# A change to a kernel

A Trainium2 kernel in raw Bass. Each change is traced through the code before it is run; then its result is given, and at the end why.

## The inputs

From the reference program:

~~~python
kernel_name = 'mk_adj_resnorm_d4_adj_r2_0249e4'
~~~

The reference program's inputs, by name, type and shape:

~~~text
x: float32 [8, 1024, 128]
adj: float32 [1024, 1024]
L0_gnn_weight: float32 [128, 128]
L0_gnn_bias: float32 [128]
L1_gnn_q: float32 [128, 128]
L1_gnn_k: float32 [128, 128]
L1_gnn_v: float32 [128, 128]
L2_gnn_g_w: float32 [257]
L2_gnn_g_b: float32 []
L2_gnn_weight: float32 [128, 128]
L2_gnn_bias: float32 [128]
L3_gnn_weight: float32 [3, 1, 128, 128]
L3_gnn_bias: float32 [1, 1, 128]
~~~

## The kernel

This version passes the check below. Parts that the changes do not touch are left out, as marked.

~~~python
import concourse.bass as bass
from concourse import mybir
from contextlib import ExitStack
import numpy as np
F32 = mybir.dt.float32
F16 = mybir.dt.float16
U32 = mybir.dt.uint32
ALU = mybir.AluOpType
ACT = mybir.ActivationFunctionType
AX = mybir.AxisListType
B, N, D = 8, 1024, 128
P = 128
C = N // P
HALF = 512
# ... lines 15 to 37 left out
V_CHUNKS = 5
# ... lines 39 to 41 left out
class Count:
# ... lines 43 to 52 left out
    def end(self):
        assert self.n == self.per, (self.n, self.per)
# ... lines 55 to 57 left out
def adj_resnorm(nc, x, adj, adj_t, w_first, w2, w3, rows, out):
    ctx = ExitStack()
    with ctx:
# ... lines 61 to 66 left out
        adjT = sb("adjT", [P, C, N])
        a_hi = sb("a_hi", [P, C, N], F16)
        a_lo = sb("a_lo", [P, C, N], F16)
        d_hi = sb("d_hi", [P, N], F16)
        d_lo = sb("d_lo", [P, N], F16)
        ident = sb("ident", [P, P])
        ident_up = sb("ident_up", [P, P], F16)
        ones = sb("ones", [P, P])
        w2_sb = sb("w2_sb", [P, D])
        w0s, ms, vs, w2s = (sb(n_, [P, 2, D], F16) for n_ in ("w0s", "ms", "vs", "w2s"))
        w3s = sb("w3s", [P, 3, 2, D], F16)
# ... lines 78 to 84 left out
        deg, dis, dis2, root_deg, eps_deg, r_scale, q_scale = (sb(n_, [P, C]) for n_ in ("deg", "dis", "dis2", "root_deg", "eps_deg", "r_scale", "q_scale"))
# ... lines 86 to 88 left out
        x0s = sb("x0s", [P, 2, C, D], F16)
        yT = sb("yT", [P, 2, N], F16)
        x1T = sb("x1T", [P, 2, N], F16)
        xts = (x1T, sb("x1Tb", [P, 2, N], F16))
        gs = (sb("g", [P, 2, N], F16), sb("gb_", [P, 2, N], F16))
        rs = sb("rs", [P, 2, N], F16)
        vhis = (sb("vhi", [P, C, AVW], F16), sb("vhib", [P, C, AVW], F16))
        vhss = (sb("vhs", [P, C, AVW], F16), sb("vhsb", [P, C, AVW], F16))
        vlos = (sb("vlo", [P, C, D], F16), sb("vlob", [P, C, D], F16))
        att = sb("att", [P, RING, N])
        p_hi, p_lo = sb("p_hi", [P, RING, N], F16), sb("p_lo", [P, RING, N], F16)
        xas = (sb("xa", [P, C, D]), sb("xb1", [P, C, D]))
        qT, kT, w0_sb, v_sb, m_sb = (xas[1][:, j] for j in range(5))
        x2s = sb("x2s", [P, 2, C, D], F16)
        one_sj = sb("one_sj", [P, C, 3], F16)
# ... lines 104 to 111 left out
        xq = sb("xq", [P, 2, N], F16)
        pq = sb("pq", [P, C, D])
        u = sb("u", [P, C, D])
        outb = sb("outb", [P, C, D])
        stats = sb("stats", [P, 5, C, 2, 3])
        pair = sb("pair", [P, C, 2])
        minus_half = sb("minus_half", [P, C])
# ... lines 119 to 124 stand in the diff
        r1 = ps("r1", [P, N])
        av = ps("av", [P, 3, HALF])
        m7 = ps("m7", [P, HALF])
        r2 = av[:].rearrange("p a n -> p (a n)")[:, 0:N]
        def cd(ap):
            return ap.rearrange("p (c d) -> p c d", c=C)
        z_all = Stage(x3, xq, rs, pq, u, outb, r0)
        z_end = Stage(cd(att[:, 0]), x1T, p_hi[:, 0:2], cd(att[:, 1]), cd(att[:, 2]), cd(att[:, 3]), r1)
        names = ("w_in bc_in wq_in iu_ok x_in x1_in ident_ok const_ok m_cp w3_c m_mm w_max w_sum w_red w_ok wj_c "
                 "dg_mm dg_hi dg_lo adj_hi adj_lo adj_up deg_ok sc_ok b3_ok "
                 "norm_sq norm_r dis_ok x_max x_sum x_st x_hi x_lo "
                 "y0_mm y0_hi y0_lo p0_mm e0_c e0 x1t_mm x1t_hi x1t_lo g_mm g_hi g_lo v_mm v_hi v_s v_lo "
                 "s_mm th ex pm ph pl av_mm e1a e1a_c x2_hi sj_c e1b "
                 "xx_mm xb_c xb_ok y2_mm y2_hi y2_lo rr_mm p2_mm l2_c x3t_mm x3t_hi x3t_lo "
                 "r_mm r_hi r_lo p_mm p_cp u_mm u_ok t_mm q_ok q_hi q_lo o_mm fa f_c stored").split()
        names += [f"ln{k_}{end}" for k_ in range(4) for end in ("", "_r", "_v", "_a")]
        S = {n_: sem(n_) for n_ in names}
# ... lines 142 to 144 left out
        def half(h):
            return slice(h * HALF, (h + 1) * HALF)
# ... lines 147 to 149 left out
            return slice(h * C // 2, (h + 1) * C // 2)
        def is_first(i, n):
            return isinstance(i, int) and i == n
        def x0_of(b):
            return outb if b == 1 else x0
# ... lines 155 to 161 stand in the diff
        def _(sp):
            sp.dma_start(x0[:], x[0]).then_inc(S["x_in"], 16)
            for c in range(C):
                sp.dma_start(adjT[:, c, :], adj_t[chunk(c)]).then_inc(adj_in[c], 16)
                if c == 0:
                    sp.dma_start(xas[1][:, 0:4], w_first).then_inc(S["wq_in"], 16)
            sp.dma_start(x0_of(1)[:], x[1]).then_inc(S["x1_in"], 16)
            sp.dma_start(bias[:], rows.partition_broadcast(P)).then_inc(S["bc_in"], 16)
            for c in range(C):
                if c == len(row_bufs):
                    sp.dma_start(w2_sb[:], w2).then_inc(S["w_in"], 16)
                    sp.dma_start(w3_sb, w3).then_inc(S["w_in"], 16)
                if c >= len(row_bufs):
                    sp.wait_ge(S["deg_ok"], c - len(row_bufs) + 1)
                sp.dma_start(row_bufs[c % len(row_bufs)], adj[chunk(c)]).then_inc(row_in[c], 16)
# ... lines 177 to 187 left out
            for h, (first, end) in enumerate(END_PARTS):
                sp.wait_ge(S["ln3_v"], h + 1)
                sp.wait_ge(S["ln3_a"], B + h)
                sp.dma_start(out_v[B - 1][:, first:end], z_end.outb[:, first:end]).then_inc(S["stored"], 16)
            sp.wait_ge(S["stored"], 16 * (B + 1))
        @block.gpsimd
        def _(pool):
# ... lines 195 to 202 left out
            def norm_root(k_, b):
                pool.wait_ge(S[f"ln{k_}"], LN_LINKS[k_] * b + LN_ARG[k_])
                inverse_root(small[:, k_, ROOT], small[:, k_, ARG]).then_inc(S[f"ln{k_}_r"], 1)
            def row_root(b):
                pool.wait_ge(S["e0_c"], row_links(b + 1))
# ... lines 208 to 217 stand in the diff
                if i >= 2:
                    norm_root(3, i - 2)
                norm_root(1, i)
                row_root(i + 1)
                norm_root(0, i + 1)
# ... lines 223 to 225 left out
            norm_root(2, B - 2)
            norm_root(3, B - 3)
            norm_root(2, B - 1)
            norm_root(3, B - 2)
            for h, part in enumerate(END_PARTS):
                hc = slice(*part)
# ... lines 232 to 235 left out
        def _(act):
            def copy(dst, src, scale=1.0, **more):
                return nc.scalar.activation(dst, src, ACT.Copy, scale=scale, **more)
            def x0_hi(b):
                act.wait_ge(S["x_st"], 5 * (b + 1))
                copy(x0s[:, 0], x0_of(b)[:], xinv[:]).then_inc(S["x_hi"], 1)
            for c in range(C):
                act.wait_ge(adj_in[c], 16)
                if c < C - 1:
                    copy(a_hi[:, c], adjT[:, c], ADJ_UP).then_inc(S["adj_hi"], 1)
                else:
                    for h in range(2):
                        copy(a_hi[:, c, half(h)], adjT[:, c, half(h)], ADJ_UP).then_inc(S["adj_hi"], 1)
                if c == 0:
                    x0_hi(0)
                if c == 1:
                    act.wait_ge(S["m_mm"], 1)
                    copy(m_sb, m7[:, 2 * P:3 * P]).then_inc(S["m_cp"], 1)
            def scale_adj(first, last_):
                for c in range(first, last_):
                    act.wait_ge(S["adj_lo"], c + 1 if c < C - 1 else C + 1)
                    copy(adjT[:, c], adjT[:, c], LO_UP * P_UP).then_inc(S["adj_up"], 1)
# ... lines 258 to 264 stand in the diff
                for c in range(C):
                    l_ = copy(b3_rows[:, c], b3_bc[:], root_deg[:, c:c + 1])
                l_.then_inc(S["b3_ok"], 1)
            def norm(k_, b, t, first, end=C):
                act.wait_ge(S[f"ln{k_}"], LN_LINKS[k_] * (b + 1))
                for j in range(first, end):
                    l_ = nc.scalar.activation(t[:, j], t[:, j], ACT.Identity, scale=small[:, k_, ROOT, j:j + 1],
                                              bias=small[:, k_, SHIFT, j:j + 1])
                if end == C:
                    l_.then_inc(S[f"ln{k_}_a"], 1)
            def copy_x2(b):
                act.wait_ge(S["ln1_v"], b + 1)
                act.wait_ge(S["ln1_a"], b + 1)
                if not is_first(b, 0):
                    act.wait_ge(S["y2_mm"], 2 * b)
                copy(x2s[:, 0], xas[b % 2][:], X_UP).then_inc(S["x2_hi"], 1)
            def y2_hi(b, h):
                act.wait_ge(S["y2_mm"], 2 * b + h + 1)
                copy(yT[:, 0, half(h)], y2_src(b, h), Y2_DOWN).then_inc(S["y2_hi"], 1)
            def x3t_hi(z, b, h):
                act.wait_ge(S["x3t_mm"], 2 * b + h + 1)
                copy(z.xq[:, 0, half(h)], z.acc[:, half(h)], X_UP).then_inc(S["x3t_hi"], 1)
            def r_hi(z, b, h):
                act.wait_ge(S["r_mm"], 2 * b + h + 1)
                for j in range(h * C // 2, (h + 1) * C // 2):
                    l_ = copy(z.gr[:, 0, chunk(j)], r2[:, chunk(j)], r_scale[:, j:j + 1])
                l_.then_inc(S["r_hi"], 1)
            def p_copy(z, b):
                act.wait_ge(S["p_mm"], b + 1)
                copy(z.pq[:], cd(z.acc[:]), R_DOWN * Q_DOWN).then_inc(S["p_cp"], 1)
            def q_hi(z, b, h):
# ... lines 296 to 298 left out
                for j in range(h * C // 2, (h + 1) * C // 2):
                    l_ = copy(z.xq[:, 0, chunk(j)], z.pq[:, j], q_scale[:, j:j + 1])
                l_.then_inc(S["q_hi"], 1)
            def y0_hi(b, h, src):
                act.wait_ge(S["y0_mm"], 2 * b + h + 1)
                copy(yT[:, 0, half(h)], src, Y0_DOWN).then_inc(S["y0_hi"], 1)
            def x1t_hi(b, src):
                for h in range(2):
                    act.wait_ge(S["x1t_mm"], 2 * b + h + 1)
                    copy(xts[b % 2][:, 0, half(h)], src[:, half(h)], X_UP).then_inc(S["x1t_hi"], 1)
            def g_hi(b, src):
                for h in range(2):
                    act.wait_ge(S["g_mm"], 2 * b + h + 1)
                    copy(gs[b % 2][:, 0, half(h)], src[:, half(h)], W_DOWN).then_inc(S["g_hi"], 1)
            def v_hi(b, src):
                for h in range(2):
                    act.wait_ge(S["v_mm"], 2 * b + h + 1)
                    copy(vhis[b % 2][:, half_chunks(h), 0:D], cd(src[:])[:, half_chunks(h)], W_DOWN).then_inc(S["v_hi"], 1)
            def v_scaled(b):
                act.wait_ge(S["v_hi"], 2 * (b + 1))
                copy(vhss[b % 2][:, :, 0:D], vhis[b % 2][:, :, 0:D], 1.0 / LO_UP).then_inc(S["v_s"], 1)
            def exponent(i, t):
# ... lines 321 to 324 left out
                dst = (r1, r0)[(t + (i == 0)) % 2]
                nc.scalar.activation(att[:, s], dst[:], ACT.Tanh, scale=c_tanh).then_inc(S["th"], 1)
                act.wait_ge(S["th"], t8 + t + 1)
                nc.scalar.activation(att[:, s], att[:, s], ACT.Exp, scale=TANH_CAP).then_inc(S["ex"], 1)
            def p_hi_part(i, t):
# ... lines 330 to 333 left out
                copy(p_hi[:, s], att[:, s], 1.0 / LO_UP).then_inc(S["ph"], 1)
            def row_squares(b, h):
                act.wait_ge(S["e0_c"], row_links(b) + 2 + h)
                for j in range(h * C // 2, (h + 1) * C // 2):
                    l_ = nc.scalar.activation(tmp[:, j], xas[b % 2][:, j], ACT.Square, accum_out=small[:, 4, 0, j:j + 1])
                l_.then_inc(S["norm_sq"], 1)
            def start():
                scale_adj(0, 3)
                y0_hi(0, 0, r1[:, half(0)])
                y0_hi(0, 1, r1[:, half(1)])
                degrees(0, 3)
                x0_hi(1)
                for h in range(2):
                    act.wait_ge(S["dg_mm"], h + 1)
                    copy(d_hi[:, half(h)], r0[:, half(h)], 1.0 / ADJ_UP).then_inc(S["dg_hi"], 1)
                scale_adj(3, C)
                degrees(3, 6)
                act.wait_ge(S["p0_mm"], 2)
                y0_hi(1, 0, m7[:])
                norm(0, 0, xas[0], V_CHUNKS)
                x1t_hi(0, r1)
                degrees(6, 7)
                g_hi(0, r2)
                y0_hi(1, 1, av[:, 2])
# ... lines 358 to 376 stand in the diff
                        norm(1, 0, xas[0], V_CHUNKS)
                        copy_x2(0)
# ... lines 379 to 384 stand in the diff
                    if t >= 1:
                        p_hi_part(i, t - 1)
                    if t == 5 and i < B - 1:
                        act.wait_ge(S["p0_mm"], 2 * (i + 1))
                        y2_hi(i - 1, 0)
# ... lines 390 to 400 stand in the diff
                if last:
                    norm(3, i - 2, outb, 0, C // 2)
                    act.wait_ge(S["o_mm"], 2 * (i - 1))
                for h in range(2):
                    x3t_hi(z_all, i - 1, h)
                y0_hi(i + 1, 1, r1[:, half(1)])
                r_hi(z_all, i - 1, 0)
                if last:
# ... lines 409 to 413 left out
                norm(1, i, xas[i % 2], V_CHUNKS)
                q_hi(z_all, i - 1, 0)
                if last:
                    norm(3, i - 2, outb, C // 2)
                copy_x2(i)
                q_hi(z_all, i - 1, 1)
                norm(0, i + 1, xas[(i + 1) % 2], V_CHUNKS)
                x1t_hi(i + 1, r1)
                g_hi(i + 1, r2)
                v_hi(i + 1, r1)
                v_scaled(i + 1)
# ... lines 425 to 430 left out
            xa = xas[(B - 1) % 2]
# ... lines 432 to 437 left out
            def last_x2(h):
                act.wait_ge(S["ln1_v"], B + h)
                act.wait_ge(S["ln1_a"], B + h)
                copy(x2s[:, 0, half_chunks(h)], xa[:, half_chunks(h)], X_UP).then_inc(S["x2_hi"], 1)
            y2_hi(B - 2, 0)
            last_norm(0)
            y2_hi(B - 2, 1)
# ... lines 445 to 447 left out
            norm(2, B - 2, x3, V_CHUNKS)
            act.wait_ge(S["p2_mm"], B - 1)
            for h in range(2):
                y2_hi(B - 1, h)
# ... lines 452 to 458 left out
            norm(3, B - 3, outb, 0)
            norm(2, B - 1, z_end.x3, V_CHUNKS)
# ... lines 461 to 469 left out
            norm(3, B - 2, outb, 0)
            for h, (first, end) in enumerate(END_PARTS):
                act.wait_ge(S["ln3"], LN_LINKS[3] * (B - 1) + 2 * LN_ARG[3] + 1 + h)
                for j in range((first + end) // 2, end):
# ... lines 474 to 477 left out
        def _(dve):
# ... lines 479 to 489 left out
            def ln_arg(k_, b, cs=slice(0, C), at=None, before=0):
# ... lines 491 to 511 left out
                ch.end()
# ... lines 513 to 520 left out
            def ln_norm(k_, b, t):
                dve.wait_ge(S[f"ln{k_}"], LN_LINKS[k_] * (b + 1))
                sm = small[:, k_]
                for j in range(V_CHUNKS):
# ... lines 525 to 528 left out
            nc.vector.memset(x1T[:, 0, half(0)], 1.0)
            nc.vector.memset(vhis[0][:, :, D:D + 1], 1.0)
            nc.vector.memset(vhss[0][:, :, D:D + 1], 1.0 / LO_UP).then_inc(S["const_ok"], 1)
            def x0_max(b):
                if b == 1:
                    dve.wait_ge(S["x1_in"], 16)
                else:
                    dve.wait_ge(S["x_in"], 16 * max(b, 1))
                nc.vector.tensor_reduce(xmax[:], x0_of(b)[:].rearrange("p c d -> p (c d)"), AX.X, ALU.max,
                                        apply_absolute_value=True).then_inc(S["x_max"], 1)
            def x0_scale_read(b):
                dve.wait_ge(S["x_sum"], b + 1)
                ts(xpow[:], m7[:, 4:5], MIN_MAX, None, ALU.max).then_inc(S["x_st"], 1)
            def x0_scales(b):
                ch = Count(dve, S["x_st"], b, 5)
                ch.n = 1
                ch.wait()
                ch.link(ts(xpow[:].bitcast(U32), xpow[:].bitcast(U32), POW2_MASK, None, ALU.bitwise_and))
                ch.link(nc.vector.reciprocal(xinv[:], xpow[:]))
                ch.mark(ts(c_y0[:], xpow[:], 1.0 / SUM_UP, None, ALU.mult))
                ch.mark(ts(xinv[:], xinv[:], SUM_UP, None, ALU.mult))
                ch.end()
            def x0_lo(b):
                dve.wait_ge(S["x_hi"], b + 1)
                stt(x0s[:, 1], x0_of(b)[:], xinv[:], x0s[:, 0], ALU.mult, ALU.subtract).then_inc(S["x_lo"], 1)
            dve.wait_ge(S["ident_ok"], 3)
            ts(ident_up[:], ident[:], ADJ_UP, None, ALU.mult).then_inc(S["iu_ok"], 1)
            x0_max(0)
            x0_scale_read(0)
            x0_scales(0)
            w_ch = Count(dve, S["w_red"], 0, 20)
# ... lines 560 to 567 left out
            def third_layer_weights():
# ... lines 569 to 574 left out
                ch.end()
            def later_max():
                weights_max(3, (w2_sb[:], w3c.rearrange("p k d -> p (k d)")))
            def weights_scale(part, cs):
                n_ = cs.stop - cs.start
                dve.wait_ge(S["w_sum"], part + 1)
                w_ch.link(ts(wpow[:, cs], m7[:, 3 * P:3 * P + n_], MIN_MAX, None, ALU.max))
                w_ch.link(ts(wpow[:, cs].bitcast(U32), wpow[:, cs].bitcast(U32), POW2_MASK, None, ALU.bitwise_and))
                w_ch.link(nc.vector.reciprocal(winv[:, cs], wpow[:, cs]))
                w_ch.link(ts(winv[:, cs], winv[:, cs], SUM_UP, None, ALU.mult))
# ... lines 585 to 592 left out
            def weights_split(*which):
                parts = ((w0_sb, w0s[:, 0], w0s[:, 1]), (m_sb, ms[:, 0], ms[:, 1]),
                         (v_sb, vs[:, 0], vs[:, 1]), (w2_sb[:], w2s[:, 0], w2s[:, 1]),
                         (w3c, w3s[:, :, 0], w3s[:, :, 1]))
                for j in which:
# ... lines 598 to 613 stand in the diff
                parts = [slice(0, N)] if c < C - 1 else [half(0), half(1)]
                for n_, part in enumerate(parts):
                    dve.wait_ge(S["adj_hi"], c + 1 + n_)
                    stt(a_lo[:, c, part], adjT[:, c, part], ADJ_UP, a_hi[:, c, part], ALU.mult,
                        ALU.subtract).then_inc(S["adj_lo"], 1)
                if c == 0:
                    x0_lo(0)
                if c == 2:
                    first_max()
                if c == 4:
                    weights_scale(0, slice(0, 3))
                    first_coefs()
                    weights_split(0)
            def row_scales():
                dve.wait_ge(S["dis_ok"], 1)
                tt(dis2[:], dis[:], dis[:], ALU.mult)
                stt(r_scale[:], dis[:], -R_DOWN, dis[:], ALU.mult, ALU.mult)
                stt(q_scale[:], dis[:], -1.0, dis[:], ALU.mult, ALU.mult)
                ts(eps_deg[:], deg[:], EPS, None, ALU.mult)
                nc.vector.memset(vhis[1][:, :, D:D + 1], 1.0)
                nc.vector.memset(vhss[1][:, :, D:D + 1], 1.0 / LO_UP)
                tt(root_deg[:], deg[:], dis[:], ALU.mult).then_inc(S["sc_ok"], 1)
# ... lines 636 to 638 left out
            def y2_lo(b, h):
                split_lo(yT[:, 1, half(h)], y2_src(b, h), Y2_DOWN, yT[:, 0, half(h)], "y2", 2 * b + h + 1)
# ... lines 641 to 643 left out
            def sums(b):
# ... lines 645 to 649 left out
                ch.end()
# ... lines 651 to 655 left out
            def l2_rank_one(ch, z, b):
                ch.wait()
                for j in range(C):
                    l_ = stt(z.x3[:, j], tmp[:, 0], sig[:, j:j + 1], xas[b % 2][:, j], ALU.mult, ALU.add)
# ... lines 660 to 663 left out
            def l2_end(ch, z, b):
                dve.wait_ge(S["p2_mm"], b + 1)
                ch.link(stt(z.x3[:], cd(z.acc[:]), c_l2, z.x3[:], ALU.mult, ALU.add))
                ch.end()
            def x3t_lo(z, b, h):
                split_lo(z.xq[:, 1, half(h)], z.acc[:, half(h)], X_UP, z.xq[:, 0, half(h)], "x3t", 2 * b + h + 1)
# ... lines 670 to 675 left out
            def u_part(z, b):
                dve.wait_ge(S["u_mm"], b + 1)
                if is_first(b, 0):
# ... lines 679 to 692 left out
            def end_sum(b, h):
                hc = half_chunks(h)
                dve.wait_ge(S["o_mm"], 2 * b + h + 1)
                stt(u[:, hc], cd(r0[:])[:, hc], c_o, u[:, hc], ALU.mult, ALU.add).then_inc(S["fa"], 1)
            def row_sums(b):
# ... lines 698 to 704 left out
                ch.end()
            def attention_residual(b, j):
                o = (j % 3) * AVW
                xa = xas[b % 2]
# ... lines 709 to 711 left out
            def sj_step(ch, b, step, low=True):
                if step == 0:
                    dve.wait_ge(S["ln1_a"], b + 1 + is_first(b, B - 1))
                    dve.wait_ge(S["ln1_v"], b + 1 + is_first(b, B - 1))
                    ch.link(tt(tmp[:], xas[b % 2][:], row(wj_bc[:]), ALU.mult))
# ... lines 717 to 719 left out
                if step == 2:
                    ch.link(tt(tmp[:], xas[b % 2][:], row(wi_bc[:]), ALU.mult))
                    if low:
                        sj_low()
                if step == 3:
                    ch.link(nc.vector.tensor_reduce(sig[:], tmp[:], AX.X, ALU.add))
                    ch.link(ts(sig[:], sig[:], wr_gb[:, 1:2], None, ALU.add))
                    ch.end()
            def x2_lo(b):
                dve.wait_ge(S["x2_hi"], b + 1)
                stt(x2s[:, 1], xas[b % 2][:], X_UP, x2s[:, 0], ALU.mult, ALU.subtract).then_inc(S["e1b"], 1)
# ... lines 731 to 738 left out
            def y0_lo(b, h, src):
                split_lo(yT[:, 1, half(h)], src, Y0_DOWN, yT[:, 0, half(h)], "y0", 2 * b + h + 1)
            def x1t_lo(b, src):
                for h in range(2):
                    split_lo(xts[b % 2][:, 1, half(h)], src[:, half(h)], X_UP, xts[b % 2][:, 0, half(h)], "x1t", 2 * b + h + 1)
            def g_lo(b, src):
                for h in range(2):
                    split_lo(gs[b % 2][:, 1, half(h)], src[:, half(h)], W_DOWN, gs[b % 2][:, 0, half(h)], "g", 2 * b + h + 1)
# ... lines 747 to 750 left out
            class Rows:
                def __init__(self, b):
                    self.b, self.xa = b, xas[b % 2]
# ... lines 754 to 770 left out
                def arg(self):
# ... lines 772 to 779 left out
                    ch.end()
# ... lines 781 to 786 left out
            def start():
                rows = Rows(0)
                rows.begin()
                x0_max(1)
                y0_lo(0, 0, r1[:, half(0)])
                y0_lo(0, 1, r1[:, half(1)])
                dve.wait_ge(S["bc_in"], 16)
                rows.y_half(0, r1[:])
                x0_scale_read(1)
                x0_scales(1)
# ... lines 797 to 800 left out
                x0_lo(1)
                for h in range(2):
                    split_lo(d_lo[:, half(h)], r0[:, half(h)], 1.0 / ADJ_UP, d_hi[:, half(h)], "dg", h + 1)
                third_layer_weights()
                rows.residual()
                ln_begin(0, 0, xas[0])
                weights_split(1, 2)
                later_max()
                ln_shift(0, 0)
# ... lines 810 to 818 stand in the diff
                rows.y_half(1, r2)
                dve.wait_ge(S["adj_up"], C)
# ... lines 821 to 835 stand in the diff
                        ln_begin(0, 1, xas[1])
# ... lines 837 to 860 stand in the diff
                p_lo_part(1, 2)
# ... lines 862 to 875 stand in the diff
                mask(1, 7)
                p_lo_part(1, 6)
                p_lo_part(1, 7)
                y2_lo(0, 0)
                sj_step(sj_ch, 0, 2, False)
# ... lines 881 to 892 stand in the diff
                if i > 2:
                    dve.wait_ge(S["stored"], 16 * (i - 2))
                stt(outb[:], u[:], 0.0, x3[:], ALU.max, ALU.add).then_inc(S["f_c"], 1)
            def front(i):
                nxt = i < B - 1
                l2_ch = Count(dve, S["l2_c"], i - 1, L2_LINKS)
                sums_read(i - 1, m7)
                if nxt:
                    x0_scale_read(i + 1)
                sums(i - 1)
                mask(i, 0)
                l2_read(l2_ch, i - 1, m7)
                if nxt:
                    x0_scales(i + 1)
                for t in range(1, C):
# ... lines 908 to 914 left out
                    if t == 5 and nxt:
                        y2_lo(i - 1, 0)
                p_lo_part(i, C - 1)
                if nxt:
                    x0_lo(i + 1)
                return l2_ch
            def back(i, l2_ch):
# ... lines 922 to 929 stand in the diff
                l2_end(l2_ch, z_all, i - 1)
                ln_begin(2, i - 1, x3)
                if last:
                    ln_arg(3, i - 2)
                row_sums(i)
# ... lines 935 to 938 left out
                y0_lo(i + 1, 0, r1[:, half(0)])
                if last:
# ... lines 941 to 951 left out
                y0_lo(i + 1, 1, r1[:, half(1)])
# ... lines 953 to 971 left out
                x1t_lo(i + 1, r1)
                sj_step(sj_ch, i, 2)
                end_sum(i - 1, 0)
                g_lo(i + 1, r2)
                v_lo(i + 1, r1)
                if i + 2 < B:
                    x0_max(i + 2)
# ... lines 979 to 984 left out
            xa = xas[(B - 1) % 2]
# ... lines 986 to 1006 left out
            y2_lo(B - 2, 0)
            last_norm(0)
            last_norm(1)
            y2_lo(B - 2, 1)
            last_x2_lo(0)
            last_x2_lo(1)
            l2_ch = Count(dve, S["l2_c"], B - 2, L2_LINKS)
# ... lines 1014 to 1024 left out
            y2_lo(B - 1, 0)
            y2_lo(B - 1, 1)
# ... lines 1027 to 1030 left out
            l2_ch = Count(dve, S["l2_c"], B - 1, L2_LINKS)
# ... lines 1032 to 1068 left out
            def end_part(h, first, end):
                hc = slice(first, end)
# ... lines 1071 to 1075 left out
                chunk_stats(END, z.outb, range(first, end)).then_inc(S["ln3"], 1)
                ln_arg(3, B - 1, hc, END, LN_ARG[3] * h)
            def end_norm(h, first, end):
                dve.wait_ge(S["ln3_r"], B + h)
                sm = small[:, END, :, first:end]
# ... lines 1081 to 1083 left out
                for j in range(first, (first + end) // 2):
# ... lines 1085 to 1087 left out
            for h, part in enumerate(END_PARTS):
                end_part(h, *part)
# ... lines 1090 to 1092 left out
        def _(pe):
# ... lines 1094 to 1101 left out
            mm(m7[:, 4:5], ones[:], xmax[:], start=True, stop=True).then_inc(S["x_sum"], 1)
# ... lines 1103 to 1105 left out
            mm(m7[:, 2 * P:3 * P], qT, kT, start=True, stop=True).then_inc(S["m_mm"], 1)
# ... lines 1107 to 1129 left out
            def laplacian_part(dst, src, h, first, end):
                for j in range(h * C // 2, (h + 1) * C // 2):
                    for m in range(first, end):
# ... lines 1133 to 1135 left out
            def adj_x0(h, first=0, last_=C, dst=r1, at=None, loops=True):
                own = [m for m in range(C) if m // (C // 2) == h]
                order = own + [m for m in range(C) if m not in own]
                base = h * HALF
                for n_ in range(first, last_):
                    m = order[n_]
                    if m in own and loops:
                        ends = (base, m * P, (m + 1) * P, base + HALF)
                        pieces = [(a, e) for a, e in zip(ends, ends[1:]) if a < e]
                        for x_part, hi, lo in ((0, a_hi, d_hi), (0, a_lo, d_lo), (1, a_hi, d_hi)):
                            for a, e in pieces:
                                src = lo[:, a:e] if a == m * P else hi[:, m, a:e]
                                l_ = mm(dst[:, a:e], x0s[:, x_part, m], src, start=(n_ == 0 and x_part == 0 and hi is a_hi and a == base),
                                        stop=False, skip_group_check=True)
                        continue
                    l_ = split_product(dst[:, half(h if at is None else at)], x0s[:, 0, m], x0s[:, 1, m], a_hi[:, m, half(h)],
                                       a_lo[:, m, half(h)], n_ == 0, n_ == C - 1)
                    if m in own:
                        for part in range(2):
                            mm(dst[:, chunk(m if at is None else m % (C // 2))], x0s[:, part, m], ident_up[:], start=False, stop=False,
                               skip_group_check=True)
                if last_ == C:
                    l_.then_inc(S["y0_mm"], 1)
            def loop_blocks():
                for h in range(2):
                    for m in range(h * C // 2, (h + 1) * C // 2):
                        dst = r0[:, chunk(m)]
# ... lines 1163 to 1166 left out
            def adj_x2_part(b, part, dst=None):
                h, m0 = part // 4, 2 * (part % 4)
                if part == 4 and dst is None:
                    pe.wait_ge(S["y2_lo"], 2 * b + 1)
                dst = m7[:] if dst is None else dst[:, half(h)]
                for m in range(m0, m0 + 2):
                    l_ = split_product(dst, x2s[:, 0, m], x2s[:, 1, m], a_hi[:, m, half(h)], a_lo[:, m, half(h)],
                                       m == 0, m == C - 1)
                if part % 4 == 3:
                    l_.then_inc(S["y2_mm"], 1)
# ... lines 1177 to 1186 left out
            def weights_sum(part, first, end):
                pe.wait_ge(S["w_max"], end)
                mm(m7[:, 3 * P:3 * P + end - first], ones[:], wmax[:, first:end], start=True, stop=True).then_inc(S["w_sum"], 1)
            pe.wait_ge(S["x_lo"], 1)
            for c in range(C):
                if c == 3:
                    weights_sum(0, 0, 3)
                for h in range(2):
                    if h == 0 or c == C - 1:
                        pe.wait_ge(S["adj_lo"], c + h + 1)
                    l_ = split_product(r1[:, half(h)], x0s[:, 0, c], x0s[:, 1, c], a_hi[:, c, half(h)], a_lo[:, c, half(h)],
                                       c == 0, c == C - 1)
                    if c // (C // 2) == h:
                        for part in range(2):
                            l_ = mm(r1[:, chunk(c)], x0s[:, part, c], ident_up[:], start=False, stop=False, skip_group_check=True)
                    if c == C - 1:
                        l_.then_inc(S["y0_mm"], 1)
# ... lines 1204 to 1206 left out
            def row_max_sum(b):
                pe.wait_ge(S["x_max"], b + 1)
                mm(m7[:, 4:5], ones[:], xmax[:], start=True, stop=True).then_inc(S["x_sum"], 1)
            def x1_t(b, dst):
                pe.wait_ge(S["ln0_v"], b + 1)
                transpose_half(dst, xas[b % 2], 0).then_inc(S["x1t_mm"], 1)
                pe.wait_ge(S["ln0_a"], b + 1)
                transpose_half(dst, xas[b % 2], 1).then_inc(S["x1t_mm"], 1)
            def g_product(b, dst):
                xt = xts[b % 2]
                for h in range(2):
                    pe.wait_ge(S["x1t_lo"], 2 * b + h + 1)
                    split_product(dst[:, half(h)], ms[:, 0], ms[:, 1], xt[:, 0, half(h)], xt[:, 1, half(h)],
# ... lines 1220 to 1223 left out
            def scores(i, t):
                xt, g = xts[i % 2], gs[i % 2]
                dst = (r1, r0)[(t + (i == 0)) % 2]
                for h in range(2):
                    l_ = split_product(dst[:, half(h)], xt[:, 0, chunk(t)], xt[:, 1, chunk(t)],
                                       g[:, 0, half(h)], g[:, 1, half(h)], True, True)
                l_.then_inc(S["s_mm"], 1)
            def next_scores(i, t):
                pe.wait_ge(S["th"], i * C + t - 1)
                scores(i, t)
            def attend(i, t):
                vhi, vlo, vhs = vhis[i % 2], vlos[i % 2], vhss[i % 2]
                pe.wait_ge(S["pl"], i * C + t + 1)
                s = t % RING
                for j in range(C):
                    o = (j % 3) * AVW
                    acc = av[:, j // 3, o:o + D + 1]
                    mm(acc, p_hi[:, s, chunk(j)], vhi[:, t, 0:D + 1], start=(t == 0 and j % 3 == 0), stop=False,
                       skip_group_check=True)
                    mm(acc[:, 0:D], p_hi[:, s, chunk(j)], vlo[:, t, :], start=False, stop=False, skip_group_check=True)
                    l_ = mm(acc, p_lo[:, s, chunk(j)], vhs[:, t, 0:D + 1], start=False, stop=(t == C - 1),
                            skip_group_check=True)
                l_.then_inc(S["av_mm"], 1)
            def start():
                pe.wait_ge(S["w_red"], 6)
                layer0_half(0, 0, r1)
                row_max_sum(1)
# ... lines 1251 to 1253 left out
                pe.wait_ge(S["x_lo"], 2)
                adj_x0(0, 0, C, m7, 0, False)
                adj_x0(1, 0, 4, av[:, 2], 0, False)
                x1_t(0, r1)
                adj_x0(1, 4, 6, av[:, 2], 0, False)
                pe.wait_ge(S["w_red"], 10)
                g_product(0, r2)
                adj_x0(1, 6, C, av[:, 2], 0, False)
                v_product(0, r1)
                pe.wait_ge(S["g_lo"], 2)
                scores(0, 0)
                layer0_half(1, 0, r2)
                layer0_half(1, 1, r2)
                weights_sum(1, 3, 5)
                pe.wait_ge(S["v_lo"], 2)
                scores(0, 1)
# ... lines 1270 to 1319 stand in the diff
                    if part == 0:
                        pe.wait_ge(S["l2_c"], L2_LINKS * (i - 1) + 1)
                    adj_x2_part(i - 1, part)
                pe.wait_ge(S["v_lo"], 2 * (i + 1))
                scores(i, 0)
                pe.wait_ge(S["fa"], 2 * (i - 1))
                scores(i, 1)
                if nxt:
                    pe.wait_ge(S["y2_lo"], 2 * (i - 1))
                    row_max_sum(i + 1)
                pe.wait_ge(S["e1b"], i)
                pe.wait_ge(S["y2_lo"], 2 * (i - 1))
                sum_x2(m7)
                next_scores(i, 2)
                if nxt:
                    pe.wait_ge(S["x_st"], 5 * (i + 1) + 1)
                sums_w2(m7, i - 1)
                next_scores(i, 3)
# ... lines 1338 to 1340 left out
                attend(i, 0)
                next_scores(i, 4)
                attend(i, 1)
                adj_x2(2)
                next_scores(i, 5)
                attend(i, 2)
                if nxt:
                    adj_x2(3)
                next_scores(i, 6)
                attend(i, 3)
                next_scores(i, 7)
                attend(i, 4)
                if nxt:
                    adj_x2(4)
                    attend(i, 5)
                    for part in range(5, 8):
                        adj_x2(part)
                    attend(i, 6)
                    attend(i, 7)
                else:
                    attend(i, 5)
                    attend(i, 6)
                    attend(i, 7)
                    adj_x2(3)
                    pe.wait_ge(S["th"], (i + 1) * C)
# ... lines 1366 to 1376 stand in the diff
                transpose_half(r0, x3, 0).then_inc(S["x3t_mm"], 1)
                pe.wait_ge(S["ln2_a"], i)
                transpose_half(r0, x3, 1).then_inc(S["x3t_mm"], 1)
                adj_x0(1, C - 3)
                pe.wait_ge(S["e1a"], i + 1)
# ... lines 1382 to 1384 left out
                project(r0, xq, w3s[:, 1, 0], w3s[:, 1, 1]).then_inc(S["p_mm"], 1)
# ... lines 1386 to 1389 left out
                laplacian_part(r0, rs, 0, 0, C // 2)
                pe.wait_ge(S["r_lo"], 2 * i)
                project_half(r2, xq, w3s[:, 2, 0], w3s[:, 2, 1], 1).then_inc(S["u_mm"], 1)
                laplacian_part(r0, rs, 0, C // 2, C).then_inc(S["t_mm"], 1)
                apply_laplacian(r0, rs, C // 2, C).then_inc(S["t_mm"], 1)
                pe.wait_ge(S["q_lo"], 2 * i - 1)
                laplacian_part(r0, xq, 0, 0, C // 2)
                pe.wait_ge(S["q_ok"], 2 * i)
                laplacian_part(r0, xq, 1, 0, C // 2)
                x1_t(i + 1, r1)
                pe.wait_ge(S["q_lo"], 2 * i)
                laplacian_part(r0, xq, 0, C // 2, C).then_inc(S["o_mm"], 1)
# ... lines 1402 to 1404 left out
                laplacian_part(r0, xq, 1, C // 2, C).then_inc(S["o_mm"], 1)
# ... lines 1406 to 1427 left out
            pe.wait_ge(S["y2_lo"], 2 * (B - 1))
            pe.wait_ge(S["th"], C * B)
            project(r0, yT, w2s[:, 0], w2s[:, 1]).then_inc(S["p2_mm"], 1)
            for first in (0, 2):
                pe.wait_ge(S["e1b"], B + first // 2)
                for part in (first, first + 1, first + 4, first + 5):
                    adj_x2_part(B - 1, part, r1)
# ... lines 1435 to 1438 left out
            pe.wait_ge(S["y2_lo"], 2 * B)
# ... lines 1440 to 1445 left out
            apply_laplacian(r0, rs, 0, C // 2).then_inc(S["t_mm"], 1)
            apply_laplacian(r0, rs, C // 2, C - 1)
            x3_t(z_end, B - 1)
            apply_laplacian(r0, rs, C - 1, C).then_inc(S["t_mm"], 1)
# ... lines 1450 to 1457 left out
            for h in range(2):
                apply_laplacian(r0, xq, h * C // 2, (h + 1) * C // 2).then_inc(S["o_mm"], 1)
            pe.wait_ge(S["q_lo"], 2 * B)
            for h, (first, end) in enumerate(END_PARTS):
                if h == 1:
                    pe.wait_ge(S["u_ok"], B)
                apply_laplacian((r1, r2)[h], z_end.xq, first, end).then_inc(S["o_mm"], 1)
def kernel(**inputs):
# ... lines 1466 to 1487 left out
    args.append(nc.dram_tensor("out_0", (B, N, D), _mybir.dt.float32, kind="ExternalOutput").ap())
# ... lines 1489 to 1491 left out
~~~

## The check

Each version is built for the chip and then run in the instruction-level simulator with its race detector on. The run must end, and the outputs must be finite and agree with the reference within bounds. A version can fail by a data race, a semaphore race, a deadlock, NaN or inf, wrong values, a read of memory that it has not written, or a refusal by the build. The simulator fills memory that was never written with NaN and refuses most reads of bytes that still belong to an earlier tile.

## Change 1, to the kernel above

~~~diff
--- before.py
+++ after.py
@@ -119,6 +119,7 @@
         small = sb("small", [P, 5, 8, C])
         rsum, rinv = sb("rsum", [P, 9]), sb("rinv", [P, C])
         junk = att[:].rearrange("p r n -> p (r n)").bitcast(F16)
+        last_junk = u[:].rearrange("p c d -> p (c d)").bitcast(F16)[:, 0:N]
         row_bufs = [t[:].rearrange("p c d -> p (c d)") for t in (pq, u, tmp)]
         row_bufs.append(x2s[:].rearrange("p a c d -> p (a c d)").bitcast(F32))
         r0 = ps("r0", [P, N])
@@ -155,7 +156,7 @@
         def y2_src(b, h):
             if is_first(b, B - 1):
                 return r1[:, half(h)]
-            return r0[:, half(1)] if is_first(b, B - 2) and h == 1 else m7[:]
+            return r0[:, half(1)] if b in (0, B - 2) and h == 1 else m7[:]
         def row_links(b):
             return 8 * min(b, 2) + 4 * max(b - 2, 0)
         @block.sync
@@ -208,10 +209,10 @@
                 inverse_root(small[:, 4, ROOT], small[:, 4, ARG]).then_inc(S["norm_r"], 1)
             row_root(0)
             norm_root(0, 0)
+            row_root(1)
+            norm_root(0, 1)
             pool.wait_ge(S["deg_ok"], C)
             inverse_root(dis[:], deg[:]).then_inc(S["dis_ok"], 1)
-            row_root(1)
-            norm_root(0, 1)
             norm_root(1, 0)
             for i in range(1, B - 1):
                 norm_root(2, i - 1)
@@ -258,7 +259,7 @@
             def degrees(first, last_):
                 for c in range(first, last_):
                     act.wait_ge(row_in[c], 16)
-                    copy(junk[:, c * N:(c + 1) * N], row_bufs[c % len(row_bufs)], accum_out=deg[:, c:c + 1]).then_inc(S["deg_ok"], 1)
+                    copy(junk[:, c * N:(c + 1) * N] if c < C - 1 else last_junk, row_bufs[c % len(row_bufs)], accum_out=deg[:, c:c + 1]).then_inc(S["deg_ok"], 1)
             def bias_rows():
                 act.wait_ge(S["bc_in"], 16)
                 act.wait_ge(S["sc_ok"], 1)
@@ -358,19 +359,22 @@
                 v_hi(0, r1)
                 for t in range(C):
                     exponent(0, t)
-                    if t == 0:
-                        v_scaled(0)
-                        degrees(7, 8)
+                    if t == C - 1:
+                        norm(0, 1, xas[1], V_CHUNKS)
                     if t >= 1:
                         p_hi_part(0, t - 1)
-                norm(0, 1, xas[1], V_CHUNKS)
+                    if t == 1:
+                        v_scaled(0)
+                    if t == 5:
+                        degrees(7, 8)
+                x1t_hi(1, r0)
                 p_hi_part(0, C - 1)
-                x1t_hi(1, r0)
                 g_hi(1, r1)
                 v_hi(1, r0)
-                v_scaled(1)
                 for t in range(C):
                     exponent(1, t)
+                    if t == 0:
+                        v_scaled(1)
                     if t >= 1:
                         p_hi_part(1, t - 1)
                     if t == 3:
@@ -379,6 +383,7 @@
                 p_hi_part(1, C - 1)
                 act.wait_ge(S["p0_mm"], 4)
                 y2_hi(0, 0)
+                x0_hi(2)
             def front(i):
                 for t in range(C):
                     exponent(i, t)
@@ -390,11 +395,12 @@
                 p_hi_part(i, C - 1)
             def back(i):
                 last = i >= 2
+                if last:
+                    act.wait_ge(S["y0_mm"], 2 * (i + 1))
+                    x0_hi(i + 1)
+                y2_hi(i - 1, 1)
                 if not last:
                     bias_rows()
-                act.wait_ge(S["y0_mm"], 2 * (i + 1))
-                x0_hi(i + 1)
-                y2_hi(i - 1, 1)
                 act.wait_ge(S["p2_mm"], i)
                 y0_hi(i + 1, 0, r1[:, half(0)])
                 norm(2, i - 1, x3, V_CHUNKS)
@@ -598,16 +604,19 @@
                     w, hi, lo = parts[j]
                     w_ch.link(ts(hi, w, winv[:, j:j + 1], None, ALU.mult))
                     w_ch.mark(stt(lo, w, winv[:, j:j + 1], hi, ALU.mult, ALU.subtract))
-            def gate_weights():
+            def gate_range():
                 ch = Count(dve, S["wj_c"], 0, 6)
                 ch.link(nc.vector.tensor_reduce(wjp[:, 0:1], wj_bc[:], AX.X, ALU.add, apply_absolute_value=True))
                 ch.link(ts(wjp[:, 1:2], wjp[:, 0:1], MIN_MAX, None, ALU.max))
                 ch.link(ts(wjp[:, 1:2].bitcast(U32), wjp[:, 1:2].bitcast(U32), POW2_MASK, None, ALU.bitwise_and))
                 ts(wjp[:, 3:4], wjp[:, 1:2], 1.0 / (X_UP * SJ_UP), None, ALU.mult)
                 ch.link(nc.vector.reciprocal(wjp[:, 2:3], wjp[:, 1:2]))
+                return ch
+            def gate_weights(ch):
                 ch.link(ts(wjp[:, 2:3], wjp[:, 2:3], SJ_UP, None, ALU.mult))
                 ch.link(ts(wj_bc[:], wj_bc[:], wjp[:, 2:3], None, ALU.mult))
                 ch.end()
+            def l2_coef():
                 w_ch.link(ts(c_l2, wpow[:, 3:4], 1.0 / (X_UP * SUM_UP * ADJ_UP * Y2_DOWN), None, ALU.mult))
                 w_ch.mark(ts(c_l2, c_l2, wr_gb[:, 0:1], None, ALU.mult))
             for c in range(C):
@@ -810,9 +819,11 @@
                 ln_norm(0, 0, xas[0])
                 y0_lo(1, 0, m7[:])
                 x1t_lo(0, r1)
+                wj_ch = gate_range()
                 g_lo(0, r2)
                 y0_lo(1, 1, av[:, 2])
                 v_lo(0, r1)
+                gate_weights(wj_ch)
                 rows = Rows(1)
                 rows.begin()
                 rows.y_half(0, r2)
@@ -821,15 +832,16 @@
                 mask(0, 0)
                 weights_scale(1, slice(3, 5))
                 second_coefs()
+                l2_coef()
                 for t in range(1, C):
                     mask(0, t)
+                    if t == C - 1:
+                        x1t_lo(1, r0)
                     p_lo_part(0, t - 1)
                     if t == 1:
                         rows.stats_half(0)
                         rows.stats_half(1)
                         rows.arg()
-                    if t == 2:
-                        row_scales()
                     if t == 3:
                         rows.residual()
                     if t == 4:
@@ -837,24 +849,24 @@
                     if t == 5:
                         ln_shift(0, 1)
                         ln_norm(0, 1, xas[1])
-                    if t == 6:
-                        gate_weights()
+                g_lo(1, r1)
                 p_lo_part(0, C - 1)
-                x1t_lo(1, r0)
-                g_lo(1, r1)
-                x0_max(2)
+                row_scales()
                 v_lo(1, r0)
                 row_sums(0)
                 for j in range(C):
                     l_ = attention_residual(0, j)
                 l_.then_inc(S["e1a"], 1)
                 mask(1, 0)
+                x0_max(2)
                 mask(1, 1)
                 p_lo_part(1, 0)
                 dve.wait_ge(S["e1a"], 1)
                 ln_begin(1, 0, xas[0])
                 mask(1, 2)
+                x0_scale_read(2)
                 p_lo_part(1, 1)
+                x0_scales(2)
                 ln_shift(1, 0)
                 ln_norm(1, 0, xas[0])
                 mask(1, 3)
@@ -862,14 +874,13 @@
                 x2_lo(0)
                 mask(1, 4)
                 p_lo_part(1, 3)
-                x0_scale_read(2)
-                x0_scales(2)
                 sj_ch = Count(dve, S["sj_c"], 0, 5)
                 for k_ in range(2):
                     sj_step(sj_ch, 0, k_)
                 mask(1, 5)
                 p_lo_part(1, 4)
-                weights_split(3)
+                weights_split(3, 4)
+                w_ch.end()
                 mask(1, 6)
                 p_lo_part(1, 5)
                 sj_low()
@@ -881,12 +892,11 @@
                 l2_ch = Count(dve, S["l2_c"], 0, L2_LINKS)
                 sums_read(0, m7)
                 sums(0)
-                weights_split(4)
-                w_ch.end()
+                x0_lo(2)
                 sj_step(sj_ch, 0, 3)
                 l2_read(l2_ch, 0, m7)
+                y2_lo(0, 1)
                 l2_rank_one(l2_ch, z_all, 0)
-                x0_lo(2)
                 return l2_ch
             def relu_residual(i):
                 dve.wait_ge(S["fa"], 2 * (i - 1))
@@ -922,8 +932,8 @@
                 last = i >= 2
                 xa, xn = xas[i % 2], xas[(i + 1) % 2]
                 sj_ch = Count(dve, S["sj_c"], i, 5)
-                y2_lo(i - 1, 1)
                 if last:
+                    y2_lo(i - 1, 1)
                     dve.wait_ge(S["f_c"], i - 1)
                     ln_stats(3, i - 2, outb)
                 l2_row(l2_ch, z_all)
@@ -1270,50 +1280,53 @@
                 next_scores(0, 2)
                 next_scores(0, 3)
                 pe.wait_ge(S["e0_c"], 8 + 3)
+                pe.wait_ge(S["v_s"], 1)
                 attend(0, 0)
                 for t in range(4, C):
                     next_scores(0, t)
                     attend(0, t - 3)
-                attend(0, 5)
                 pe.wait_ge(S["th"], C - 1)
                 x1_t(1, r0)
-                attend(0, 6)
+                attend(0, 5)
                 pe.wait_ge(S["th"], C)
                 g_product(1, r1)
-                attend(0, 7)
+                attend(0, 6)
                 v_product(1, r0)
                 pe.wait_ge(S["g_lo"], 4)
                 scores(1, 0)
+                attend(0, 7)
                 pe.wait_ge(S["v_lo"], 4)
                 scores(1, 1)
                 next_scores(1, 2)
                 next_scores(1, 3)
+                row_max_sum(2)
                 pe.wait_ge(S["e1a"], 1)
                 attend(1, 0)
                 next_scores(1, 4)
-                row_max_sum(2)
                 attend(1, 1)
                 next_scores(1, 5)
                 attend(1, 2)
+                next_scores(1, 6)
                 pe.wait_ge(S["x_st"], 11)
                 pe.wait_ge(S["e1b"], 1)
                 adj_x2_part(0, 0)
-                next_scores(1, 6)
                 attend(1, 3)
+                next_scores(1, 7)
                 adj_x2_part(0, 1)
-                next_scores(1, 7)
                 attend(1, 4)
                 adj_x2_part(0, 2)
                 attend(1, 5)
                 adj_x2_part(0, 3)
+                pe.wait_ge(S["th"], 2 * C)
+                adj_x2_part(0, 4, r0)
+                adj_x2_part(0, 5, r0)
                 attend(1, 6)
-                attend(1, 7)
+                adj_x2_part(0, 6, r0)
                 pe.wait_ge(S["y2_lo"], 1)
                 sum_x2(m7)
+                attend(1, 7)
                 sums_w2(m7, 0)
-                pe.wait_ge(S["l2_c"], 1)
-                for part in range(4, 8):
-                    adj_x2_part(0, part)
+                adj_x2_part(0, 7, r0)
             def front(i):
                 nxt = i < B - 1
                 def adj_x2(part):
@@ -1366,11 +1379,15 @@
                     for part in range(4, 8):
                         adj_x2_part(i - 1, part, r0)
             def back(i):
+                ahead = 2 * is_first(i, 1)
+                if ahead:
+                    pe.wait_ge(S["x_lo"], i + 2)
+                    adj_x0(0, 0, ahead)
                 pe.wait_ge(S["y2_lo"], 2 * i)
                 pe.wait_ge(S["th"], (i + 1) * C)
                 project(r0, yT, w2s[:, 0], w2s[:, 1]).then_inc(S["p2_mm"], 1)
                 pe.wait_ge(S["x_lo"], i + 2)
-                adj_x0(0)
+                adj_x0(0, ahead)
                 adj_x0(1, 0, C - 3)
                 layer0_half(i + 1, 0, r1)
                 pe.wait_ge(S["ln2_v"], i)
~~~

### Trace

1. Hunks in order.
- `last_junk`: F16 view of the first 2048 bytes of `u`.
- `y2_src`: y2(0) half 1 moves from `m7` to `r0[:, half(1)]`.
- GpSimd: `row_root(1)` and `norm_root(0, 1)` move ahead of the `deg_ok` wait.
- `degrees`: c=7 dumps into `last_junk`.
- ACT start: `norm(0,1)`, `v_scaled(0)`, `degrees(7,8)`, `x1t_hi(1)`, `v_scaled(1)` and `x0_hi(2)` move. In `back`, the `y0_mm` wait now covers only i>=2.
- DVE: `gate_weights` is split in three. `x1t_lo(1)`, `g_lo(1)`, `row_scales`, `x0_max(2)`, its scales, `weights_split(4)`, `x0_lo(2)` and `y2_lo(0,1)` move.
- PE: a `v_s` wait is added, attends move later, adj parts 4..7 go to `r0`, and the `l2_c` wait goes. `back(1)` runs two adj_x0 steps early.

2. Does the c=7 dump hit live data? `junk[:, 7*N:8*N]` is bytes 14336..16383 of `att`, inside slot 3, which holds live scores at t=5. The new target is `u`. `u` is row buffer 1, filled for c=1 and c=5; ACT reads c=5 in `degrees(3, 6)`, earlier on its queue, and ACT's own `th` waits in `exponent(0, t)` lie between. The c=7 source is buffer 3, `x2s`, so source and dump are disjoint. `x2s` is next written by `copy_x2(0)`, later on ACT. The next printed DVE write of `u` follows `row_scales`, which waits `dis_ok`, hence `deg_ok` 8. The view is legal: 1024 F16 of the 2048 available.

3. Can the GpSimd move make a cycle? `norm_root(0,1)` needs `ln_begin(0,1)` at DVE t=4, which needs no degrees. The `deg_ok` wait follows and ends when ACT reaches t=5. `row_scales` now sits after `p_lo_part(0, C-1)`, and ACT reaches t=5 without it. `bias_rows` waits `sc_ok` only in `back(1)`. No cycle.

4. Are the ones columns of `vhis[1]` and `vhss[1]` written before use? The memsets are in `row_scales`, before `e1a` on DVE, and PE waits `e1a` before `attend(1, 0)`. ACT writes columns 0:D only, so nothing overlaps.

5. Is `vhss` ready? For b=0, ACT at t=1 runs `p_hi_part(0,0)` and then `v_scaled(0)`, so `pl` no longer covers it; the new `pe.wait_ge(S["v_s"], 1)` does. For b=1, `v_scaled(1)` follows `exponent(1,0)` and precedes `p_hi_part(1,0)` at t=1. The Trainium skill (PSUM page) calls the ScalarE queue strict FIFO. `pl` 9 is the low part of that p_hi, though the body of `p_lo_part` is left out. The order through `ph` then `pl` reaches `attend(1,0)`.

6. Turnover from batch 0 to 1. For i=0, even t uses `r0` and odd t uses `r1`.
- PE waits `th` 7 (tanh of t=6, in `r0`), then runs `x1_t(1, r0)`. That needs `ln0_v` 2 from DVE t=5, and `ln0_a` 2 from ACT's `norm(0,1)` after `exponent(0,7)`.
- `exponent(0,7)` needs scores 7, issued in PE's loop before.
- ACT then does p_hi(0,6), whose slot 2 was freed by `attend(0,2)`, and `x1t_hi`. DVE does mask(0,7), then `x1t_lo`.
- `attend(0,5)` needs `pl` 6, given at DVE t=6.
- `g_product(1, r1)` waits `th` 8 and `x1t_lo` 4. `attend(0,6)` needs `pl` 7, issued just after `x1t_lo`.
- `v_product(1, r0)` writes after `x1t_lo` 4 closed both reads of `r0`.
- ACT p_hi(0,7) needs mask 7, issued before `x1t_lo`; `g_hi` follows. DVE `g_lo` precedes p_lo(0,7).
- scores(1,0) goes to `r1` after `g_lo` 4, `attend(0,7)` needs `pl` 8, and scores(1,1) goes to `r0` after `v_lo` 4.
Every wait has an earlier producer.

7. Does `row_max_sum(2)` before the `e1a` wait stall? It needs `x_max` 3, after DVE mask(1,0). That mask needs ex 9, hence scores(1,0), and sits after `row_sums(0)`, which needs `attend(0,7)`; PE issued both earlier. It writes `m7` column 4 after DVE's `weights_scale(1)` read, since DVE order puts that before x_max 3. `x0_scale_read(2)` then waits `x_sum` 3 after mask(1,2). next_scores(1,3) needs only th 10.

8. Are xinv and c_y0 overwritten early by `x0_scales(2)`? Their b=1 users are `x0_lo(1)`, which waited `x_hi` 2, and the `Rows(1)` calls, all earlier on DVE. ACT's x0_hi(1) read of xinv is closed by `x_hi` 2.

9. Counts. Gate links: 4 in `gate_range` plus 2 in `gate_weights` make 6, matching the Count. For `w_red`, PE's 6 and 10 fit 4 for the scale and 2 per split; then 14, l2 to 16, split 3 to 18, split 4 to 20. Relative order is unchanged.

10. Batch 1 attends. next_scores(1,6) waits th 13, so exponent(1,4), after `copy_x2(0)` on ACT. That needs `ln_norm(1,0)`, after p_lo(1,1) on DVE; no PE item beyond row_max_sum(2) is needed. adj parts 0..3 enter `m7` behind `x_st` 11 and `e1b` 1. attend(1,3) needs `pl` 12, so mask(1,4), ex 13: available. next_scores(1,7) needs th 14, and scores 5 is already issued.

11. Parts 4..7 use `r0` bank half 1. Tanh(1,7) last read it, and `th` 16 is waited. `adj_x2_part` with dst set skips its `y2_lo` wait, and half 1 does not touch `m7`; so was the dropped `l2_c` wait needed? It guarded `m7`, which these parts no longer write. `sum_x2(m7)` still follows `y2_lo` 1, which itself needs part 3, p_hi(1,7) and p_lo(1,7); p_hi(1,7) needs only attend(1,3) for its slot. No cycle.

12. `sums_w2` against DVE's `sums_read` in bank `m7`: the bodies are left out. Both precede and follow the same calls as before, with only `attend(1,7)` between them on PE, in `av`. That attend needs `pl` 16, issued before `y2_lo(0,0)`.

13. `y2_src(0,1)`: `b in (0, B - 2)` needs plain integers; `xas[b % 2]` indexes a tuple with such a value, so b is an int. PE's default `m7` path stays for b=1..5, agreeing with the function. ACT's `y2_hi(0,1)` opens `back(1)` and waits `y2_mm` 2 from part 7. DVE's `y2_lo(0,1)` follows `l2_read`, whose sums precede part 7 on PE. DVE's `back` skips its own call only when i=1: one call each.

14. `x0_hi(2)` lost its `y0_mm` 4 wait. ACT had just waited `p0_mm` 4, and layer0_half(1,1) follows all b=1 adj_x0 work on PE; `y0_hi(1,1)` also waited `y0_mm` 4. So `x0s` is free. `x0_lo(2)` waits `x_hi` 3, which needs only `y2_hi(0,0)`.

15. `back(1)` on PE: `ahead` is 2, after `x_lo` 3, writing `r1` half 0, whose last reader tanh(1,6) is under th 16. start=True appears at n_=0 only; `adj_x0(0, 2)` continues, and the project between goes to `r0`, after `y2_lo` 2 closed its reads. For i>=2 `ahead` is 0.

16. The riskiest access is parts 4..7 in `r0` with no `l2_c` wait, closed by `pe.wait_ge(S["th"], 2 * C)` before and `y2_lo` 2 before the project. No fault was found; the remaining doubt lies in left-out bodies (`sums_w2`, aliases of `u`). The forecast is a pass.

Verdict before the run: it passes the check (chance of passing: 85 in 100).

### Result

The version passed the check. It also gave the right result on a Trainium2 chip.

## Why change 1 passed

A near version failed with a data race:

~~~text
RaceCondition: Single-core race (core 0)
READ(vhs) without proper synchronization with prior op WRITE(vhs) which is Activation instruction #48, but this READ is only synchronized with Activation instructions through #47.
Prior Instruction I-301 : ACT Activation wait:S[v_hi]>=2 out=[dt.float16@vhs_set:[[1040, 128], [130, 8], [1, 128]]] in=[dt.float16@vhi_set:[[1040, 128], [130, 8], [1, 128]], 0, 0.00048828125, 0] func=ActivationFunctionType.Copy  update:S[v_s]++1
[cut]
~~~

From that version to this one:

~~~diff
--- before.py
+++ after.py
@@ -120,4 +120,5 @@
         rsum, rinv = sb("rsum", [P, 9]), sb("rinv", [P, C])
         junk = att[:].rearrange("p r n -> p (r n)").bitcast(F16)
+        last_junk = u[:].rearrange("p c d -> p (c d)").bitcast(F16)[:, 0:N]
         row_bufs = [t[:].rearrange("p c d -> p (c d)") for t in (pq, u, tmp)]
         row_bufs.append(x2s[:].rearrange("p a c d -> p (a c d)").bitcast(F32))
@@ -259,5 +260,5 @@
                 for c in range(first, last_):
                     act.wait_ge(row_in[c], 16)
-                    copy(junk[:, c * N:(c + 1) * N], row_bufs[c % len(row_bufs)], accum_out=deg[:, c:c + 1]).then_inc(S["deg_ok"], 1)
+                    copy(junk[:, c * N:(c + 1) * N] if c < C - 1 else last_junk, row_bufs[c % len(row_bufs)], accum_out=deg[:, c:c + 1]).then_inc(S["deg_ok"], 1)
             def bias_rows():
                 act.wait_ge(S["bc_in"], 16)
@@ -1280,4 +1281,5 @@
                 next_scores(0, 3)
                 pe.wait_ge(S["e0_c"], 8 + 3)
+                pe.wait_ge(S["v_s"], 1)
                 attend(0, 0)
                 for t in range(4, C):
~~~

The easiest place to break was the first attend of batch 0. In the kernel before the change ACT ran `v_scaled(0)` at t == 0, ahead of `p_hi_part(0, 0)` at t == 1. PE's `pe.wait_ge(S["pl"], i * C + t + 1)`, reached through that p_hi and the DVE low part, therefore also covered the write of `vhss[0]`. The change runs `p_hi_part(0, 0)` first and `v_scaled(0)` after it, both at t == 1, so `pl` at 1 says nothing about `vhs`. The added `pe.wait_ge(S["v_s"], 1)` before `attend(0, 0)` restores the order.

The near version lacks that wait. Its message names the ACT write `vhs_set`, `update:S[v_s]++1`, as instruction #48, and says the read is synchronized only through #47. The reading instruction is cut off; likely it is the `vhs[:, t, 0:D + 1]` matmul in `attend(0, 0)`.

The rule is the message's: a read on another engine needs a wait that covers the writer's own completion. Batch 1 needs no such wait, because `v_scaled(1)` at t == 0 still precedes `p_hi_part(1, 0)` at t == 1.

The other two differing hunks move the c=7 degree dump out of `att` slot 3, live at t == 5, into `u`. What the old dump would do there was not run, since the race stopped that version first.

The trace in hindsight. The forecast was right. Step 5 decided it: it saw that `pl` no longer covers `v_scaled(0)` and closed the gap with the `v_s` wait, the line whose absence the message shows. Step 2 gave the sound reason for `last_junk`. Two sentences are too strong, without harm to the forecast. Step 12 says that the calls around `sums_w2` and `sums_read` are the same as before, but on PE parts 4 to 6 now run before `sum_x2(m7)`, only part 7 follows `sums_w2`, and these parts no longer write `m7`. Step 14 says that `x_hi` 3 needs only `y2_hi(0, 0)`, but `x0_hi(2)` also waits `x_st` 15, which `x0_scales(2)` gives earlier on DVE. Step 5 leaned on the left-out body of `p_lo_part`, step 12 on those of `sums_w2` and `sums_read`, and steps 2 and 16 on unseen uses of `u`; the pass settles these for the simulator, and the chip run gave the right result.

To carry over. When a producer is moved later on its queue, past the instruction whose semaphore its consumer waits on, check that the consumer still has a wait that covers the producer's completion, such as one on the producer's own semaphore, as `v_s` here.
